# Fewer Vector-engine drains around the one-hot mask builds

A Trainium2 kernel in raw Bass, reviewed for correctness before it was run.

## The reference

~~~python
import numpy as np
import jax
import jax.numpy as jnp
def _softmax(x, axis=-1):
    return jax.nn.softmax(x, axis=axis)
def _gelu(x):
    return jax.nn.gelu(x, approximate=True)
def _silu(x):
    return jax.nn.silu(x)
def _sigmoid(x):
    return jax.nn.sigmoid(x)
def _layernorm(x, axis=-1, eps=1e-05):
    m = jnp.mean(x, axis=axis, keepdims=True)
    v = jnp.var(x, axis=axis, keepdims=True)
    return (x - m) / jnp.sqrt(v + eps)
def _scatter_add(tgt, idx, src, axis=0):
    return tgt.at[idx].add(src)
def _segment_sum(src, seg, n):
    return jax.ops.segment_sum(src, seg, n)
kernel_name = 'mk_dlrm_tower_d1_rec_r8_0af57e'
def setup_inputs(seed: int=0):
    np.random.seed(seed)
    _w = jnp.asarray
    def _rec_inputs():
        import jax
        import jax.numpy as jnp
        _tk = jax.random.key(seed)
        ids = jnp.stack([jax.random.randint(jax.random.fold_in(_tk, 200 + f), (2048,), 0, v, jnp.int32) for f, v in enumerate([1000, 12500, 1250, 125000, 1000, 12500, 1250, 1250, 1000, 12500, 12500, 12500, 1000, 1250, 1000, 1000, 12500, 12500, 1250, 12500, 1250, 1250, 1250, 1000, 1250, 1250, 1000])], axis=1)
        tbl_0 = 0.05 * jax.random.normal(jax.random.fold_in(_tk, 500 + 0), (1000, 128), jnp.float32)
        tbl_1 = 0.05 * jax.random.normal(jax.random.fold_in(_tk, 500 + 1), (12500, 128), jnp.float32)
        tbl_2 = 0.05 * jax.random.normal(jax.random.fold_in(_tk, 500 + 2), (1250, 128), jnp.float32)
        tbl_3 = 0.05 * jax.random.normal(jax.random.fold_in(_tk, 500 + 3), (125000, 128), jnp.float32)
        tbl_4 = 0.05 * jax.random.normal(jax.random.fold_in(_tk, 500 + 4), (1000, 128), jnp.float32)
        tbl_5 = 0.05 * jax.random.normal(jax.random.fold_in(_tk, 500 + 5), (12500, 128), jnp.float32)
        tbl_6 = 0.05 * jax.random.normal(jax.random.fold_in(_tk, 500 + 6), (1250, 128), jnp.float32)
        tbl_7 = 0.05 * jax.random.normal(jax.random.fold_in(_tk, 500 + 7), (1250, 128), jnp.float32)
        tbl_8 = 0.05 * jax.random.normal(jax.random.fold_in(_tk, 500 + 8), (1000, 128), jnp.float32)
        tbl_9 = 0.05 * jax.random.normal(jax.random.fold_in(_tk, 500 + 9), (12500, 128), jnp.float32)
        tbl_10 = 0.05 * jax.random.normal(jax.random.fold_in(_tk, 500 + 10), (12500, 128), jnp.float32)
        tbl_11 = 0.05 * jax.random.normal(jax.random.fold_in(_tk, 500 + 11), (12500, 128), jnp.float32)
        tbl_12 = 0.05 * jax.random.normal(jax.random.fold_in(_tk, 500 + 12), (1000, 128), jnp.float32)
        tbl_13 = 0.05 * jax.random.normal(jax.random.fold_in(_tk, 500 + 13), (1250, 128), jnp.float32)
        tbl_14 = 0.05 * jax.random.normal(jax.random.fold_in(_tk, 500 + 14), (1000, 128), jnp.float32)
        tbl_15 = 0.05 * jax.random.normal(jax.random.fold_in(_tk, 500 + 15), (1000, 128), jnp.float32)
        tbl_16 = 0.05 * jax.random.normal(jax.random.fold_in(_tk, 500 + 16), (12500, 128), jnp.float32)
        tbl_17 = 0.05 * jax.random.normal(jax.random.fold_in(_tk, 500 + 17), (12500, 128), jnp.float32)
        tbl_18 = 0.05 * jax.random.normal(jax.random.fold_in(_tk, 500 + 18), (1250, 128), jnp.float32)
        tbl_19 = 0.05 * jax.random.normal(jax.random.fold_in(_tk, 500 + 19), (12500, 128), jnp.float32)
        tbl_20 = 0.05 * jax.random.normal(jax.random.fold_in(_tk, 500 + 20), (1250, 128), jnp.float32)
        tbl_21 = 0.05 * jax.random.normal(jax.random.fold_in(_tk, 500 + 21), (1250, 128), jnp.float32)
        tbl_22 = 0.05 * jax.random.normal(jax.random.fold_in(_tk, 500 + 22), (1250, 128), jnp.float32)
        tbl_23 = 0.05 * jax.random.normal(jax.random.fold_in(_tk, 500 + 23), (1000, 128), jnp.float32)
        tbl_24 = 0.05 * jax.random.normal(jax.random.fold_in(_tk, 500 + 24), (1250, 128), jnp.float32)
        tbl_25 = 0.05 * jax.random.normal(jax.random.fold_in(_tk, 500 + 25), (1250, 128), jnp.float32)
        tbl_26 = 0.05 * jax.random.normal(jax.random.fold_in(_tk, 500 + 26), (1000, 128), jnp.float32)
        _rk = jax.random.fold_in(_tk, 7)
        r_bottom_mlp_out = 4.13588e-05 + 0.999923 * jax.random.normal(jax.random.fold_in(_rk, 101), (2048, 128), jnp.float32)
        W_top1 = 0.0405887 * jax.random.normal(jax.random.fold_in(_tk, 801), (607, 512), jnp.float32)
        W_top2 = 0.0441942 * jax.random.normal(jax.random.fold_in(_tk, 802), (512, 256), jnp.float32)
        W_top3 = 0.0625 * jax.random.normal(jax.random.fold_in(_tk, 803), (256, 1), jnp.float32)
        b_top1 = jnp.zeros((512,), jnp.float32)
        b_top2 = jnp.zeros((256,), jnp.float32)
        return (r_bottom_mlp_out, ids, tbl_0, tbl_1, tbl_2, tbl_3, tbl_4, tbl_5, tbl_6, tbl_7, tbl_8, tbl_9, tbl_10, tbl_11, tbl_12, tbl_13, tbl_14, tbl_15, tbl_16, tbl_17, tbl_18, tbl_19, tbl_20, tbl_21, tbl_22, tbl_23, tbl_24, tbl_25, tbl_26, W_top1, b_top1, W_top2, b_top2, W_top3)
    r_bottom_mlp_out, ids, tbl_0, tbl_1, tbl_2, tbl_3, tbl_4, tbl_5, tbl_6, tbl_7, tbl_8, tbl_9, tbl_10, tbl_11, tbl_12, tbl_13, tbl_14, tbl_15, tbl_16, tbl_17, tbl_18, tbl_19, tbl_20, tbl_21, tbl_22, tbl_23, tbl_24, tbl_25, tbl_26, W_top1, b_top1, W_top2, b_top2, W_top3 = _rec_inputs()
    def _L0_rec_setup():
        import jax, jax.numpy as jnp
        import numpy as np
        NUM_FEATURES = 27
        def _tril_indices(F):
            idx = []
            for i in range(F):
                for j in range(i):
                    idx.append(i * F + j)
            return np.asarray(idx, dtype=np.int32)
        TRIL_IDX = _tril_indices(NUM_FEATURES)
        key = jax.random.key(seed)
        k1, k2 = jax.random.split(key)
        B, F, D = (8192, NUM_FEATURES, 128)
        features = jax.random.normal(k1, (B, F, D), dtype=jnp.float32)
        bottom_mlp_out = jax.random.normal(k2, (B, D), dtype=jnp.float32)
        return {'features': features, 'bottom_mlp_out': bottom_mlp_out}
    _L0_rec_all = _L0_rec_setup()
    _L0_rec_in = {k: v for k, v in _L0_rec_all.items() if k in ()}
    del _L0_rec_all
    return {'r_bottom_mlp_out': r_bottom_mlp_out, 'ids': ids, 'tbl_0': tbl_0, 'tbl_1': tbl_1, 'tbl_2': tbl_2, 'tbl_3': tbl_3, 'tbl_4': tbl_4, 'tbl_5': tbl_5, 'tbl_6': tbl_6, 'tbl_7': tbl_7, 'tbl_8': tbl_8, 'tbl_9': tbl_9, 'tbl_10': tbl_10, 'tbl_11': tbl_11, 'tbl_12': tbl_12, 'tbl_13': tbl_13, 'tbl_14': tbl_14, 'tbl_15': tbl_15, 'tbl_16': tbl_16, 'tbl_17': tbl_17, 'tbl_18': tbl_18, 'tbl_19': tbl_19, 'tbl_20': tbl_20, 'tbl_21': tbl_21, 'tbl_22': tbl_22, 'tbl_23': tbl_23, 'tbl_24': tbl_24, 'tbl_25': tbl_25, 'tbl_26': tbl_26, 'W_top1': W_top1, 'b_top1': b_top1, 'W_top2': W_top2, 'b_top2': b_top2, 'W_top3': W_top3}
def reference(r_bottom_mlp_out, ids, tbl_0, tbl_1, tbl_2, tbl_3, tbl_4, tbl_5, tbl_6, tbl_7, tbl_8, tbl_9, tbl_10, tbl_11, tbl_12, tbl_13, tbl_14, tbl_15, tbl_16, tbl_17, tbl_18, tbl_19, tbl_20, tbl_21, tbl_22, tbl_23, tbl_24, tbl_25, tbl_26, W_top1, b_top1, W_top2, b_top2, W_top3):
    import jax
    import jax.numpy as jnp
    def _L0_rec_ref(features, bottom_mlp_out):
        import jax, jax.numpy as jnp
        import numpy as np
        NUM_FEATURES = 27
        def _tril_indices(F):
            idx = []
            for i in range(F):
                for j in range(i):
                    idx.append(i * F + j)
            return np.asarray(idx, dtype=np.int32)
        TRIL_IDX = _tril_indices(NUM_FEATURES)
        B = features.shape[0]
        F = features.shape[1]
        interactions = jnp.einsum('bfd,bgd->bfg', features, features)
        interactions = interactions.reshape(B, F * F)
        x = interactions[:, TRIL_IDX]
        return jnp.concatenate([bottom_mlp_out, x], axis=1)
    e = jnp.stack([tbl_0[ids[:, 0]], tbl_1[ids[:, 1]], tbl_2[ids[:, 2]], tbl_3[ids[:, 3]], tbl_4[ids[:, 4]], tbl_5[ids[:, 5]], tbl_6[ids[:, 6]], tbl_7[ids[:, 7]], tbl_8[ids[:, 8]], tbl_9[ids[:, 9]], tbl_10[ids[:, 10]], tbl_11[ids[:, 11]], tbl_12[ids[:, 12]], tbl_13[ids[:, 13]], tbl_14[ids[:, 14]], tbl_15[ids[:, 15]], tbl_16[ids[:, 16]], tbl_17[ids[:, 17]], tbl_18[ids[:, 18]], tbl_19[ids[:, 19]], tbl_20[ids[:, 20]], tbl_21[ids[:, 21]], tbl_22[ids[:, 22]], tbl_23[ids[:, 23]], tbl_24[ids[:, 24]], tbl_25[ids[:, 25]], tbl_26[ids[:, 26]]], axis=1)
    z = _L0_rec_ref(e, r_bottom_mlp_out)
    z = z.reshape(z.shape[0], -1)
    h = jnp.concatenate([z, r_bottom_mlp_out], axis=1)
    h = jnp.maximum(h @ W_top1 + b_top1, 0.0)
    h = jnp.maximum(h @ W_top2 + b_top2, 0.0)
    y = h @ W_top3
    return y
_drawn_inputs = setup_inputs
def setup_inputs(seed=0):
    import zlib
    import numpy as np
    out = dict(_drawn_inputs(seed))
    spreads = {'b_top1': (0.0, 0.1), 'b_top2': (0.0, 0.1)}
    factors = {'tbl_0': 4.814,
     'tbl_1': 5.115,
     'tbl_2': 4.435,
     'tbl_3': 4.078,
     'tbl_4': 4.742,
     'tbl_5': 4.479,
     'tbl_6': 4.946,
     'tbl_7': 4.196,
     'tbl_8': 4.596,
     'tbl_9': 4.935,
     'tbl_10': 4.397,
     'tbl_11': 4.657,
     'tbl_12': 4.541,
     'tbl_13': 4.353,
     'tbl_14': 4.649,
     'tbl_15': 4.95,
     'tbl_16': 4.77,
     'tbl_17': 4.954,
     'tbl_18': 4.184,
     'tbl_19': 4.291,
     'tbl_20': 4.373,
     'tbl_21': 4.833,
     'tbl_22': 4.613,
     'tbl_23': 4.921,
     'tbl_24': 4.393,
     'tbl_25': 4.892,
     'tbl_26': 4.622}
    for name, (base, spread) in spreads.items():
        noise = np.random.default_rng([zlib.crc32(name.encode()), seed]).standard_normal(out[name].shape)
        drawn = base * np.exp(spread * noise) if base else spread * noise
        out[name] = jnp.asarray(drawn.astype(out[name].dtype))
    for name, factor in factors.items():
        out[name] = (out[name] * factor).astype(out[name].dtype)
    return out
~~~

## The kernel before

This version passed the check below.

~~~python
import concourse.bass as bass
from concourse import mybir
from contextlib import ExitStack
B = 2048
F = 27
D = 128
VOCAB = [1000, 12500, 1250, 125000, 1000, 12500, 1250, 1250, 1000, 12500, 12500, 12500, 1000, 1250,
         1000, 1000, 12500, 12500, 1250, 12500, 1250, 1250, 1250, 1000, 1250, 1250, 1000]
N1, N2 = 512, 256
PAIRS = F * (F - 1) // 2
ROWS = 125
SMALLEST = [f for f in range(F) if VOCAB[f] == 8 * ROWS]
NEXT = [f for f in range(F) if VOCAB[f] == 10 * ROWS]
HOT_TABLES = SMALLEST[:4] + NEXT[:1] + SMALLEST[4:6] + NEXT[1:2] + SMALLEST[6:]
HOT = len(HOT_TABLES)
GATHERED_TABLES = [f for f in range(F) if f not in HOT_TABLES]
GATHERED = len(GATHERED_TABLES)
ORDER = HOT_TABLES + GATHERED_TABLES
CHUNKS = [VOCAB[f] // ROWS for f in HOT_TABLES]
HALF = 128
HALVES = B // HALF
TILE = 2 * HALF
WINDOW = 4
WIDE = WINDOW * HALF
OWN = [[(0, 1)], [(2, 3), (4,)], [(5, 6), (7,)], [(8, 9)]]
PARTS = 2
MASKS = 5
SLOTS = 2
STAGES = 3
PAD = 32
PACK = 2
GRAM_ROWS = (PACK - 1) * PAD + F - 1
COLUMNS = 64
STRIPS = 128 // COLUMNS
STRIP = 16
SET = STRIPS * STRIP
SETS = HALF // SET
X_CHUNKS = 3
WEIGHT_LOADS = 6 + X_CHUNKS
SPLIT = 112
Y_COLUMNS = 32
Y_STRIPS = 128 // Y_COLUMNS
def spread(count, most):
    n = -(-count // most)
    sizes = [count // n + (i < count % n) for i in range(n)]
    return [(sum(sizes[:i]), size) for i, size in enumerate(sizes)]
GROUPS = spread(GATHERED, 4)
NG = len(GROUPS)
RING = 2 * NG
BLOCKS = [(F - X_CHUNKS - 3 * r, F - 1 - 3 * r) for r in range(-(-(F - 1) // X_CHUNKS))]
BLOCK_ROW = [sum(n for _, n in BLOCKS[:r]) for r in range(len(BLOCKS))]
X_ROWS = [sum(n for i, n in BLOCKS if i + c > 0) for c in range(X_CHUNKS)]
assert max(X_ROWS) <= 128
LAST = HALVES - 1
TILES = HALVES // 2
UNITS = TILES + 1
BANKS = 3
def used(n, b):
    return (n - b + BANKS - 1) // BANKS
LOOKUPS = [(ks, 0, m + 1) for m in range(WINDOW) for ks in OWN[m] if len(ks) == 2]
FRONT = len(LOOKUPS)
AFTER = []
for h in range(LAST):
    AFTER.append([len(LOOKUPS) + i for i in range(len(OWN[h % WINDOW]))])
    LOOKUPS += [(ks, h + 1, min(WINDOW, LAST - h)) for ks in OWN[h % WINDOW]]
ENTRIES = [CHUNKS[ks[0]] * len(ks) // 2 for ks, _, _ in LOOKUPS]
def entries_to(n):
    return sum(ENTRIES[:n])
def owner(entry):
    return max(n for n in range(len(LOOKUPS)) if entries_to(n) <= entry)
def lookup_fills(n):
    return [("lookup", n, k) for k in LOOKUPS[n][0]]
LATE = {ks[0]: m for m in range(WINDOW) for ks in OWN[m] if len(ks) == 1}
SPLITS = [k for k in range(HOT) if k not in LATE] + list(LATE)
EXTRA = [[k for k, m in LATE.items() if h <= m] for h in range(max(LATE.values()) + 1)]
EXTRA_IDS = [(h, k) for h, ks in enumerate(EXTRA) for k in ks]
def groups_of(h):
    return range(NG + (h < len(EXTRA)))
FRONT_ORDER = [("lookup", 0), ("lookup", 1), ("transpose", 0, 0), ("transpose", 0, 1), ("lookup", 2),
               ("transpose", 0, 2), ("transpose", 0, 3), ("transpose", 0, 4), ("transpose", 0, 5), ("lookup", 3)]
assert FRONT == 4 and NG == 5
FILLS = []
for what in FRONT_ORDER:
    FILLS += lookup_fills(what[1]) if what[0] == "lookup" else [what]
FRONT_FILLS = len(FILLS)
for h in range(HALVES):
    if h > 0:
        FILLS += [("transpose", h, g) for g in groups_of(h)]
    if h < LAST:
        for n in AFTER[h]:
            FILLS += lookup_fills(n)
NUMBER = {what: n for n, what in enumerate(FILLS)}
def transpose_fill(h, g):
    return NUMBER["transpose", h, g]
def lookup_fill(n, k):
    return NUMBER["lookup", n, k]
def on_scalar(fill):
    return fill < FRONT_FILLS or fill % 2 == 1
def unit_columns(u):
    if u < TILES - 1:
        return u % 2, 0, TILE
    return (TILES - 1) % 2, (u - TILES + 1) * HALF, HALF
def build(nc, tables, idx_d, hot_ids_d, bottom_d, w1_d, wa_d, wb_d, b1_d, w2_d, b2_d, w3_d, ident_d, rowid_d, out_d):
    fp32, i32 = mybir.dt.float32, mybir.dt.int32
    f32r = mybir.dt.float32r
    ALU = mybir.AluOpType
    ACT = mybir.ActivationFunctionType
    ctx = ExitStack()
    with ctx:
        def sb(name, shape, dt):
            return ctx.enter_context(nc.sbuf_tensor(name, shape, dt))
        def ps(name, shape):
            return ctx.enter_context(nc.psum_tensor(name, shape, fp32))
        def sem(name):
            return ctx.enter_context(nc.semaphore(name))
        idx = sb("idx", [128, HALVES * GATHERED + len(EXTRA_IDS)], i32)
        rows = sb("rows", [128, 2, GATHERED * D], fp32)
        eT = sb("eT", [128, HALF, PAD], fp32)
        eH = sb("eH", [128, HOT, WIDE], fp32)
        pairs = sb("pairs", [128, (F - 1) * HALF], fp32)
        x = sb("x", [128, 2, 2, X_CHUNKS * HALF], fp32)
        bottom = sb("bottom", [128, 2, TILE], fp32)
        parts = [sb(f"parts{k}", [128, PARTS, CHUNKS[k] * D], f32r) for k in range(HOT)]
        mask = sb("mask", [128, MASKS, 2 * WIDE], f32r)
        hot_i = sb("hot_i", [128, SLOTS, 2 * WIDE], i32)
        rowid = sb("rowid", [128, 8 + 10], fp32)
        ident = sb("ident", [128, 128], fp32)
        w1 = sb("w1", [128, X_CHUNKS + 1, N1], fp32)
        w2 = sb("w2", [128, N1 // 128, N2], fp32)
        w3 = sb("w3", [128, N2 // 128, Y_COLUMNS], fp32)
        b1 = sb("b1", [128, N1 // 128], fp32)
        b2 = sb("b2", [128, N2 // 128], fp32)
        h1 = sb("h1", [128, N1 // 128, TILE], fp32)
        wb = h1[:, 0:N1 // TILE, :].rearrange("p m s -> p (m s)")
        h2 = sb("h2", [128, N2 // 128, TILE], fp32)
        y = sb("y", [128, TILE // Y_STRIPS], fp32)
        col_bank = [ps(f"col_bank{b}", [128, 512]) for b in range(BANKS)]
        gram_bank = [ps(f"gram_bank{b}", [128, STRIP // PACK, 32 * PACK]) for b in range(BANKS)]
        mlp_bank = [ps(f"mlp_bank{b}", [128, 2, TILE]) for b in range(2)]
        extra_gathered = [sem(f"extra_gathered{h}") for h in range(len(EXTRA))]
        idx_loaded = sem("idx_loaded")
        gathered = [sem(f"gathered{s}") for s in range(RING)]
        rowid_loaded = sem("rowid_loaded")
        ident_loaded = sem("ident_loaded")
        weights_loaded = sem("weights_loaded")
        w1_summed = sem("w1_summed")
        pads_cleared = sem("pads_cleared")
        table_loaded = [sem(f"table_loaded{s}") for s in range(STAGES)]
        high_made = sem("high_made")
        low_made = sem("low_made")
        hot_ids_loaded = [sem(f"hot_ids_loaded{s}") for s in range(SLOTS)]
        masks_made = sem("masks_made")
        masks_used = sem("masks_used")
        col_full = [sem(f"col_full{b}") for b in range(BANKS)]
        col_copied = [sem(f"col_copied{b}") for b in range(BANKS)]
        hot_copied = sem("hot_copied")
        gram_full = [sem(f"gram_full{b}") for b in range(BANKS)]
        gram_copied = [sem(f"gram_copied{b}") for b in range(BANKS)]
        x_loaded = [sem(f"x_loaded{p}") for p in range(2)]
        last_x_loaded = sem("last_x_loaded")
        bottom_loaded = [sem(f"bottom_loaded{p}") for p in range(2)]
        l1_full = sem("l1_full")
        h1_made = sem("h1_made")
        l2_full = sem("l2_full")
        h2_made = sem("h2_made")
        l3_full = sem("l3_full")
        y_made = sem("y_made")
        y_stored = sem("y_stored")
        def rows_of(h, g):
            first, size = GROUPS[g]
            return rows[:, h % 2, first * D:(first + size) * D]
        def stage_of(k):
            at = SPLITS.index(k) % STAGES * 8 * D
            return pairs[:, at:at + CHUNKS[k] * D]
        def extra_row(h, k):
            at = (h % 2 * len(LATE) + list(LATE).index(k)) * D
            return h1[:, 2:4, :].rearrange("p m s -> p (m s)")[:, at:at + D]
        def row_of(k, c):
            at = c if CHUNKS[k] == 8 else 8 + c
            return rowid[0:ROWS, at:at + 1]
        def gathered_count(h, g):
            n = h * NG + g
            return 16 * sum(GROUPS[k % NG][1] for k in range(n % RING, n + 1, RING))
        def transposed(h, g):
            n = transpose_fill(h, g)
            if g == NG:
                ks = EXTRA[h]
                step = ks[1] - ks[0] if len(ks) == 2 else 1
                return eT[:, :, ks[0]:ks[-1] + 1:step], \
                    col_bank[n % BANKS][:, 0:len(ks) * HALF].rearrange("p (f s) -> p s f", s=HALF)
            return eT[:, :, HOT + GROUPS[g][0]:HOT + GROUPS[g][0] + GROUPS[g][1]], \
                col_bank[n % BANKS][:, 0:GROUPS[g][1] * HALF].rearrange("p (f s) -> p s f", s=HALF)
        def looked_up(n, k):
            _, _, wide = LOOKUPS[n]
            first = (WINDOW - wide) * HALF if n < FRONT else 0
            return eH[:, k, first:first + wide * HALF], col_bank[lookup_fill(n, k) % BANKS][:, 0:wide * HALF]
        def pairs_of(s, t, j):
            a = s * SET + t * STRIP
            return pairs[0:F - 1, :].rearrange("p (g s) -> p g s", s=HALF)[:, :, a + j:a + STRIP:PACK]
        def gram_of(b, t, j):
            row = COLUMNS * t + PAD * j
            return gram_bank[b][row:row + F - 1, :, j * (F - 1):(j + 1) * (F - 1)].rearrange("p q g -> p g q")
        def x_block(h, r):
            (i, n), row = BLOCKS[r], BLOCK_ROW[r]
            c = max(0, 1 - i)
            return x[row:row + n, h // 2 % 2, h % 2, c * HALF:X_CHUNKS * HALF], \
                pairs[0:n, (i + c - 1) * HALF:(i + X_CHUNKS - 1) * HALF]
        def layer1_out(u, m):
            if u == TILES:
                return (*col_bank, gram_bank[1].rearrange("p q g -> p (q g)"))[m][:, 0:HALF]
            _, at, size = unit_columns(u)
            return mlp_bank[m // 2][:, m % 2, at:at + size]
        def layer2_out(u, m):
            if u == TILES:
                return gram_bank[2].rearrange("p q g -> p (q g)")[:, m * HALF:(m + 1) * HALF]
            _, at, size = unit_columns(u)
            return mlp_bank[0][:, m, at:at + size]
        def layer3_out(u):
            _, _, size = unit_columns(u)
            if u == TILES:
                return gram_bank[0].rearrange("p q g -> p (q g)")[:, 0:size // Y_STRIPS]
            return mlp_bank[1][:, 0, 0:size // Y_STRIPS]
        block = ctx.enter_context(nc.Block())
        @block.gpsimd
        def _(pool):
            pool.wait_ge(idx_loaded, 16)
            for h in range(HALVES):
                for g, (first, size) in enumerate(GROUPS):
                    before = h * NG + g - RING
                    if before >= 0:
                        n = transpose_fill(before // NG, before % NG)
                        pool.wait_ge(col_full[n % BANKS], n // BANKS + 1)
                    if h >= 2 and g == 0:
                        last = (h - 1) * SETS - 1
                        pool.wait_ge(gram_full[last % BANKS], last // BANKS + 1)
                    for i in range(size):
                        f = first + i
                        pool.indirect_dma_start(
                            out=rows_of(h, g)[:, i * D:(i + 1) * D], out_offset=None, in_=tables[GATHERED_TABLES[f]],
                            in_offset=bass.IndirectOffsetOnAxis(ap=idx[:, h * GATHERED + f:h * GATHERED + f + 1], axis=0),
                        ).then_inc(gathered[(h * NG + g) % RING], 16)
                if h < len(EXTRA):
                    if h >= 2:
                        n = transpose_fill(h - 2, NG)
                        pool.wait_ge(col_full[n % BANKS], n // BANKS + 1)
                    for k in EXTRA[h]:
                        at = HALVES * GATHERED + EXTRA_IDS.index((h, k))
                        pool.indirect_dma_start(
                            out=extra_row(h, k), out_offset=None, in_=tables[HOT_TABLES[k]],
                            in_offset=bass.IndirectOffsetOnAxis(ap=idx[:, at:at + 1], axis=0),
                        ).then_inc(extra_gathered[h], 16)
            for b in range(BANKS):
                pool.wait_ge(gram_copied[b], STRIPS * used(HALVES * SETS, b))
            for r in range(2, len(BLOCKS), 3):
                out, src = x_block(LAST, r)
                pool.dma_start(out, src).then_inc(last_x_loaded, 16)
        @block.sync
        def _(sp):
            def load_table(k):
                src = tables[HOT_TABLES[k]].rearrange("(p c) d -> p (c d)", c=CHUNKS[k])
                for a, b in ((0, SPLIT), (SPLIT, ROWS)):
                    sp.dma_start(stage_of(k)[a:b, :], src[a:b, :]).then_inc(table_loaded[SPLITS.index(k) % STAGES], 16)
            def load_hot_ids(n):
                ks, _, wide = LOOKUPS[n]
                size = len(ks) * wide * HALF
                if n >= SLOTS:
                    sp.wait_ge(masks_made, entries_to(n - SLOTS + 1))
                src = hot_ids_d[n:n + 1, 0:size]
                sp.dma_start(hot_i[:, n % SLOTS, 0:size], src.broadcast_to([128, size])).then_inc(hot_ids_loaded[n % SLOTS], 16)
            def load_bottom(t):
                if t >= 2:
                    sp.wait_ge(l1_full, 2 * (t - 1))
                sp.dma_start(bottom[:, t % 2, :], bottom_d[:, t * TILE:(t + 1) * TILE]).then_inc(bottom_loaded[t % 2], 16)
            def load_x(h, blocks):
                for b in range(BANKS):
                    sp.wait_ge(gram_copied[b], STRIPS * used((h + 1) * SETS, b))
                for r in blocks:
                    out, src = x_block(h, r)
                    sp.dma_start(out, src).then_inc(x_loaded[h % 2], 16)
            def store_y(t):
                sp.wait_ge(y_made, UNITS if t == TILES - 1 else t + 1)
                parts_of_y = 2 if t == TILES - 1 else 1
                out = out_d[:, t * TILE:(t + 1) * TILE].rearrange("a (h c s) -> c (a h) s", h=parts_of_y, c=Y_STRIPS)
                src = y[0:128:Y_COLUMNS, :].rearrange("c (h s) -> c h s", h=parts_of_y)
                sp.dma_start(out, src).then_inc(y_stored, 16)
            sp.dma_start(idx[:, :], idx_d).then_inc(idx_loaded, 16)
            load_table(SPLITS[0])
            load_hot_ids(0)
            sp.dma_start(rowid[:, :], rowid_d).then_inc(rowid_loaded, 16)
            load_table(SPLITS[1])
            load_table(SPLITS[2])
            load_hot_ids(1)
            sp.dma_start(ident[:, :], ident_d).then_inc(ident_loaded, 16)
            for i in range(STAGES, HOT):
                sp.wait_ge(low_made, i - 1 if i == HOT - 1 else i - STAGES + 1)
                load_table(SPLITS[i])
                if i in (4, 6):
                    load_hot_ids(i // 2)
            load_hot_ids(FRONT)
            sp.dma_start(w1[:, X_CHUNKS, :], wa_d).then_inc(weights_loaded, 16)
            sp.dma_start(wb, wb_d).then_inc(weights_loaded, 16)
            for c in range(X_CHUNKS):
                sp.dma_start(w1[0:X_ROWS[c], c, :], w1_d[0:X_ROWS[c], c * N1:(c + 1) * N1]).then_inc(weights_loaded, 16)
            sp.dma_start(w2[:, :, :], w2_d.rearrange("(c p) n -> p c n", p=128)).then_inc(weights_loaded, 16)
            sp.dma_start(w3[:, :, :].rearrange("p c m -> p (c m)"), w3_d).then_inc(weights_loaded, 16)
            sp.dma_start(b1[:, :], b1_d).then_inc(weights_loaded, 16)
            sp.dma_start(b2[:, :], b2_d).then_inc(weights_loaded, 16)
            for n in range(FRONT + 1, AFTER[1][0] + 1):
                load_hot_ids(n)
            for h in range(HALVES):
                if h % 2 == 0:
                    load_bottom(h // 2)
                    if h >= 4:
                        store_y(h // 2 - 2)
                load_x(h, range(0, len(BLOCKS), 3) if h == LAST else range(len(BLOCKS)))
                if h + 1 < LAST:
                    for n in AFTER[h + 1][1:] + (AFTER[h + 2][:1] if h + 2 < LAST else []):
                        load_hot_ids(n)
            store_y(TILES - 2)
            store_y(TILES - 1)
            sp.wait_ge(y_stored, 16 * TILES)
        @block.scalar
        def _(act):
            def make_high(k):
                i = SPLITS.index(k)
                act.wait_ge(table_loaded[i % STAGES], 32 * (i // STAGES) + 32)
                nc.scalar.activation(parts[k][0:ROWS, 0, :], stage_of(k)[0:ROWS, :], ACT.Copy).then_inc(high_made, 1)
            def copy_lookup(n):
                for k in LOOKUPS[n][0]:
                    fill = lookup_fill(n, k)
                    if on_scalar(fill):
                        act.wait_ge(col_full[fill % BANKS], fill // BANKS + 1)
                        out, src = looked_up(n, k)
                        nc.scalar.activation(out, src, ACT.Copy).then_inc(col_copied[fill % BANKS], 1)
            def copy_transposed(h, g):
                fill = transpose_fill(h, g)
                if on_scalar(fill):
                    act.wait_ge(col_full[fill % BANKS], fill // BANKS + 1)
                    out, src = transposed(h, g)
                    nc.scalar.activation(out, src, ACT.Copy).then_inc(col_copied[fill % BANKS], 1)
            def place_hot(h, m):
                ks = [k for k in sum(OWN[m], ()) if h >= len(EXTRA) or k not in EXTRA[h]]
                at, first, last = (h - m - 1) % WINDOW * HALF, ks[0], ks[-1] + 1
                return nc.scalar.activation(eT[:, :, first:last].rearrange("p s f -> p f s"),
                                            eH[:, first:last, at:at + HALF], ACT.Copy)
            def place_early(h):
                for b in range(BANKS):
                    act.wait_ge(gram_full[b], used(h * SETS, b))
                for m in range(WINDOW):
                    if m != (h - 1) % WINDOW:
                        place_hot(h, m)
            def place_late(h):
                for n in AFTER[h - 1]:
                    for k in LOOKUPS[n][0]:
                        fill = lookup_fill(n, k)
                        act.wait_ge(col_copied[fill % BANKS], fill // BANKS + 1)
                place_hot(h, (h - 1) % WINDOW).then_inc(hot_copied, 1)
            def copy_pairs(h):
                if h > 0:
                    act.wait_ge(x_loaded[(h - 1) % 2], 16 * len(BLOCKS) * ((h - 1) // 2 + 1))
                else:
                    act.wait_ge(low_made, HOT)
                for s in range(SETS):
                    n = h * SETS + s
                    act.wait_ge(gram_full[n % BANKS], n // BANKS + 1)
                    for j in range(PACK):
                        last = nc.scalar.activation(pairs_of(s, 1, j), gram_of(n % BANKS, 1, j), ACT.Copy)
                    last.then_inc(gram_copied[n % BANKS], 1)
            def relu1(u, b):
                _, at, size = unit_columns(u)
                act.wait_ge(l1_full, 2 * u + b + 1)
                if u == 0 and b == 0:
                    act.wait_ge(w1_summed, 1)
                for m in range(2 * b, 2 * b + 2):
                    last = nc.scalar.activation(h1[:, m, at:at + size], layer1_out(u, m), ACT.Relu, bias=b1[:, m:m + 1])
                last.then_inc(h1_made, 1)
            def relu2(u):
                _, at, size = unit_columns(u)
                act.wait_ge(l2_full, u + 1)
                for m in range(2):
                    last = nc.scalar.activation(h2[:, m, at:at + size], layer2_out(u, m), ACT.Relu, bias=b2[:, m:m + 1])
                last.then_inc(h2_made, 1)
            def copy_y(u):
                _, at, size = unit_columns(u)
                act.wait_ge(l3_full, u + 1)
                if u > 0:
                    act.wait_ge(y_stored, 16 * min(u, TILES - 1))
                nc.scalar.activation(y[:, at // Y_STRIPS:(at + size) // Y_STRIPS], layer3_out(u), ACT.Copy).then_inc(y_made, 1)
            for k in SPLITS[0:3]:
                make_high(k)
            copy_lookup(0)
            for k in SPLITS[3:6]:
                make_high(k)
            copy_lookup(1)
            copy_transposed(0, 0)
            copy_transposed(0, 1)
            for k in SPLITS[6:8]:
                make_high(k)
            copy_lookup(2)
            for g in (2, 3, 4, 5):
                copy_transposed(0, g)
            for k in LATE:
                make_high(k)
            for m in range(WINDOW):
                for n in [n for n in range(FRONT) if LOOKUPS[n][0] in OWN[m]]:
                    if n == FRONT - 1:
                        copy_lookup(n)
                    for k in LOOKUPS[n][0]:
                        fill = lookup_fill(n, k)
                        act.wait_ge(col_copied[fill % BANKS], fill // BANKS + 1)
                last = place_hot(0, m)
            last.then_inc(hot_copied, 1)
            act.wait_ge(weights_loaded, 16 * WEIGHT_LOADS)
            copy_pairs(0)
            place_early(1)
            for n in AFTER[0]:
                copy_lookup(n)
            place_late(1)
            for h in range(1, HALVES):
                for g in groups_of(h):
                    copy_transposed(h, g)
                if h % 2 == 0 and h >= 4:
                    copy_y(h // 2 - 2)
                copy_pairs(h)
                if h % 2 == 0:
                    relu1(h // 2 - 1, 0)
                elif h >= 3:
                    relu2(h // 2 - 1)
                if h < LAST:
                    place_early(h + 1)
                    for n in AFTER[h]:
                        copy_lookup(n)
                    place_late(h + 1)
                if h % 2 == 0:
                    relu1(h // 2 - 1, 1)
            for b in range(BANKS):
                act.wait_ge(gram_copied[b], STRIPS * used(HALVES * SETS, b))
            for r in range(1, len(BLOCKS), 3):
                out, src = x_block(LAST, r)
                nc.scalar.dma_start(out, src).then_inc(x_loaded[LAST % 2], 16)
            copy_y(TILES - 2)
            relu1(TILES - 1, 0)
            relu1(TILES - 1, 1)
            relu2(TILES - 1)
            for m in range(N1 // 128):
                act.wait_ge(l1_full, 2 * TILES + m + 1)
                nc.scalar.activation(h1[:, m, HALF:TILE], layer1_out(TILES, m), ACT.Relu, bias=b1[:, m:m + 1])\
                    .then_inc(h1_made, 1)
            relu2(TILES)
            for u in range(TILES - 1, UNITS):
                copy_y(u)
        @block.vector
        def _(dve):
            nc.vector.memset(eT[:, :, F:PAD], 0.0).then_inc(pads_cleared, 1)
            def make_masks(n, part=slice(None)):
                ks, _, wide = LOOKUPS[n]
                size = wide * HALF
                dve.wait_ge(hot_ids_loaded[n % SLOTS], 16 * (n // SLOTS) + 16)
                for c in range(ENTRIES[n])[part]:
                    entry = entries_to(n) + c
                    if entry >= MASKS:
                        old = owner(entry - MASKS)
                        at = entry - MASKS - entries_to(old)
                        if at < ENTRIES[old] - 1:
                            dve.wait_ge(masks_used, entries_to(old) - old + at + 1)
                        else:
                            fill = lookup_fill(old, LOOKUPS[old][0][-1])
                            dve.wait_ge(col_full[fill % BANKS], fill // BANKS + 1)
                    ids = hot_i[0:ROWS, n % SLOTS, 0:len(ks) * size]
                    if len(ks) == 2:
                        last = nc.vector.tensor_scalar(mask[0:ROWS, entry % MASKS, 0:2 * size], ids, row_of(ks[0], c), None,
                                                       ALU.is_equal)
                    else:
                        for i in range(2):
                            last = nc.vector.tensor_scalar(mask[0:ROWS, entry % MASKS, i * size:(i + 1) * size], ids,
                                                           row_of(ks[0], 2 * c + i), None, ALU.is_equal)
                    last.then_inc(masks_made, 1)
                    dve.drain()
            def copy_lookup(n):
                for k in LOOKUPS[n][0]:
                    fill = lookup_fill(n, k)
                    if not on_scalar(fill):
                        dve.wait_ge(col_full[fill % BANKS], fill // BANKS + 1)
                        dve.wait_ge(hot_copied, LOOKUPS[n][1])
                        out, src = looked_up(n, k)
                        nc.vector.tensor_copy(out, src).then_inc(col_copied[fill % BANKS], 1)
            def copy_transposed(h, g):
                fill = transpose_fill(h, g)
                if not on_scalar(fill):
                    dve.wait_ge(col_full[fill % BANKS], fill // BANKS + 1)
                    out, src = transposed(h, g)
                    nc.vector.tensor_copy(out, src).then_inc(col_copied[fill % BANKS], 1)
            def copy_pairs(h):
                if h > 0:
                    dve.wait_ge(x_loaded[(h - 1) % 2], 16 * len(BLOCKS) * ((h - 1) // 2 + 1))
                for s in range(SETS):
                    n = h * SETS + s
                    dve.wait_ge(gram_full[n % BANKS], n // BANKS + 1)
                    for j in range(PACK):
                        last = nc.vector.tensor_copy(pairs_of(s, 0, j), gram_of(n % BANKS, 0, j))
                    last.then_inc(gram_copied[n % BANKS], 1)
            dve.wait_ge(rowid_loaded, 16)
            def make_low(k):
                dve.wait_ge(high_made, SPLITS.index(k) + 1)
                nc.vector.tensor_tensor(parts[k][0:ROWS, 1, :], stage_of(k)[0:ROWS, :],
                                        parts[k][0:ROWS, 0, :].bitcast(fp32), ALU.subtract).then_inc(low_made, 1)
            for n in range(FRONT):
                for k in LOOKUPS[n][0]:
                    make_low(k)
                make_masks(n)
            def make_entries(first, end):
                for n in range(FRONT, len(LOOKUPS)):
                    a, b = max(first, entries_to(n)), min(end, entries_to(n + 1))
                    if a < b:
                        make_masks(n, slice(a - entries_to(n), b - entries_to(n)))
            def masks_behind_gram(h):
                n = AFTER[h][0]
                pair_used = entries_to(n + 1) + MASKS
                make_entries(entries_to(n) + MASKS, pair_used)
                copy_lookup(n)
                for single in AFTER[h][1:]:
                    make_entries(pair_used, entries_to(single + 1) + MASKS)
                    copy_lookup(single)
            for k in LATE:
                make_low(k)
            ahead = entries_to(FRONT) + MASKS
            make_entries(entries_to(FRONT), ahead - 2)
            copy_pairs(0)
            make_entries(ahead - 2, ahead)
            masks_behind_gram(0)
            dve.wait_ge(weights_loaded, 16 * WEIGHT_LOADS)
            nc.vector.tensor_tensor(w1[:, X_CHUNKS, :], w1[:, X_CHUNKS, :], wb, ALU.add).then_inc(w1_summed, 1)
            for h in range(1, HALVES):
                for g in groups_of(h):
                    copy_transposed(h, g)
                copy_pairs(h)
                if h < LAST:
                    masks_behind_gram(h)
        @block.tensor
        def _(pe):
            def fill_free(fill):
                if fill >= BANKS:
                    pe.wait_ge(col_copied[fill % BANKS], fill // BANKS)
            def look_up(n):
                ks, _, wide = LOOKUPS[n]
                size, chunks = wide * HALF, CHUNKS[ks[0]]
                for k in ks:
                    fill_free(lookup_fill(n, k))
                    if n < FRONT or k in LATE and n == AFTER[LATE[k]][1]:
                        pe.wait_ge(low_made, SPLITS.index(k) + 1)
                for c in range(chunks):
                    entry = entries_to(n) + c * len(ks) // 2
                    if len(ks) == 2 or c % 2 == 0:
                        pe.wait_ge(masks_made, entry + 1)
                    for i, k in enumerate(ks):
                        fill = lookup_fill(n, k)
                        at = (i if len(ks) == 2 else c % 2) * size
                        for part in range(PARTS):
                            last = nc.tensor.matmul(
                                col_bank[fill % BANKS][:, 0:size], parts[k][0:ROWS, part, c * D:(c + 1) * D],
                                mask[0:ROWS, entry % MASKS, at:at + size], start=(c == 0 and part == 0),
                                stop=(c == chunks - 1 and part == PARTS - 1))
                        if c == chunks - 1:
                            last.then_inc(col_full[fill % BANKS], 1)
                    if c < chunks - 1 and (len(ks) == 2 or c % 2 == 1):
                        last.then_inc(masks_used, 1)
            def transpose(h, g):
                fill = transpose_fill(h, g)
                if g == NG:
                    pe.wait_ge(extra_gathered[h], 16 * len(EXTRA[h]))
                    sources = [extra_row(h, k) for k in EXTRA[h]]
                else:
                    pe.wait_ge(gathered[(h * NG + g) % RING], gathered_count(h, g))
                    sources = [rows_of(h, g)[:, i * D:(i + 1) * D] for i in range(GROUPS[g][1])]
                fill_free(fill)
                for i, src in enumerate(sources):
                    last = nc.tensor.transpose(col_bank[fill % BANKS][:, i * HALF:(i + 1) * HALF], src, ident[:, :])
                last.then_inc(col_full[fill % BANKS], 1)
            def multiply_pairs(h):
                for g in groups_of(h)[-3:]:
                    fill = transpose_fill(h, g)
                    pe.wait_ge(col_copied[fill % BANKS], fill // BANKS + 1)
                pe.wait_ge(hot_copied, h + 1)
                for s in range(SETS):
                    n = h * SETS + s
                    if n >= BANKS:
                        pe.wait_ge(gram_copied[n % BANKS], STRIPS * (n // BANKS))
                    for q in range(STRIP // PACK):
                        for t in range(STRIPS):
                            a = s * SET + t * STRIP + q * PACK
                            last = nc.tensor.matmul(
                                gram_bank[n % BANKS][COLUMNS * t:COLUMNS * t + GRAM_ROWS, q, 0:PACK * (F - 1)],
                                eT[:, a:a + PACK, :].rearrange("p s f -> p (s f)")[:, 0:GRAM_ROWS],
                                eT[:, a:a + PACK, 1:F], start=True, stop=True)
                    last.then_inc(gram_full[n % BANKS], 1)
            def layer1(u, blocks):
                buf, at, size = unit_columns(u)
                for m in blocks:
                    if m == 0:
                        for half in ((0, 1) if u < TILES - 1 else (0,)):
                            pe.wait_ge(x_loaded[half], 16 * len(BLOCKS) * (u + 1))
                        pe.wait_ge(bottom_loaded[buf], 16 * (u // 2 + 1))
                        if u > 0:
                            pe.wait_ge(h2_made, u)
                    if m == 2 and u > 0:
                        pe.wait_ge(y_made, u)
                    nc.tensor.matmul(layer1_out(u, m), w1[:, X_CHUNKS, m * 128:(m + 1) * 128], bottom[:, buf, at:at + size],
                                     start=True, stop=False)
                    for c in range(X_CHUNKS):
                        k = X_ROWS[c]
                        last = nc.tensor.matmul(layer1_out(u, m).rearrange("p (h s) -> p h s", s=HALF),
                                                w1[0:k, c, m * 128:(m + 1) * 128],
                                                x[0:k, buf, at // HALF:(at + size) // HALF, c * HALF:(c + 1) * HALF],
                                                start=False, stop=(c == X_CHUNKS - 1))
                    if m % 2 == 1:
                        last.then_inc(l1_full, 1)
            def last_layer1_bottom():
                pe.wait_ge(gram_copied[1], STRIPS * used(HALVES * SETS, 1))
                for m in range(N1 // 128):
                    nc.tensor.matmul(layer1_out(TILES, m), w1[:, X_CHUNKS, m * 128:(m + 1) * 128],
                                     bottom[:, (TILES - 1) % 2, HALF:TILE], start=True, stop=False)
            def last_layer1_pairs():
                direct = sum(1 for r in range(len(BLOCKS)) if r % 3 != 2)
                pe.wait_ge(x_loaded[LAST % 2], 16 * (len(BLOCKS) * (TILES - 1) + direct))
                pe.wait_ge(last_x_loaded, 16 * (len(BLOCKS) - direct))
                for m in range(N1 // 128):
                    for c in range(X_CHUNKS):
                        k = X_ROWS[c]
                        last = nc.tensor.matmul(layer1_out(TILES, m), w1[0:k, c, m * 128:(m + 1) * 128],
                                                x[0:k, (TILES - 1) % 2, 1, c * HALF:(c + 1) * HALF],
                                                start=False, stop=(c == X_CHUNKS - 1))
                    last.then_inc(l1_full, 1)
            def layer2(u):
                _, at, size = unit_columns(u)
                pe.wait_ge(h1_made, 2 * u + (2 if u < TILES else 4))
                for m in range(N2 // 128):
                    for c in range(N1 // 128):
                        last = nc.tensor.matmul(layer2_out(u, m), w2[:, c, m * 128:(m + 1) * 128],
                                                h1[:, c, at:at + size], start=(c == 0), stop=(c == N1 // 128 - 1))
                last.then_inc(l2_full, 1)
            def layer3(u):
                _, at, size = unit_columns(u)
                pe.wait_ge(h2_made, u + 1)
                part = size // Y_STRIPS
                for c in range(N2 // 128):
                    for t in range(Y_STRIPS):
                        last = nc.tensor.matmul(layer3_out(u)[t * Y_COLUMNS:(t + 1) * Y_COLUMNS, :], w3[:, c, :],
                                                h2[:, c, at + t * part:at + (t + 1) * part],
                                                start=(c == 0), stop=(c == N2 // 128 - 1))
                last.then_inc(l3_full, 1)
            for what, *which in FRONT_ORDER:
                if what == "lookup":
                    look_up(*which)
                else:
                    if which[1] == 0:
                        pe.wait_ge(ident_loaded, 16)
                    transpose(*which)
            pe.wait_ge(pads_cleared, 1)
            multiply_pairs(0)
            for n in AFTER[0]:
                look_up(n)
            for h in range(1, LAST):
                for g in groups_of(h):
                    transpose(h, g)
                if h % 2 == 0:
                    if h >= 4:
                        layer3(h // 2 - 2)
                    if h == 2:
                        pe.wait_ge(weights_loaded, 16 * WEIGHT_LOADS)
                        pe.wait_ge(w1_summed, 1)
                    layer1(h // 2 - 1, range(2))
                elif h >= 3:
                    layer2(h // 2 - 1)
                multiply_pairs(h)
                for n in AFTER[h]:
                    look_up(n)
                if h % 2 == 0:
                    layer1(h // 2 - 1, range(2, 4))
            for g in range(NG):
                transpose(LAST, g)
            layer2(TILES - 2)
            multiply_pairs(LAST)
            layer3(TILES - 2)
            layer1(TILES - 1, range(4))
            last_layer1_bottom()
            layer2(TILES - 1)
            last_layer1_pairs()
            layer2(TILES)
            layer3(TILES - 1)
            layer3(TILES)
def kernel(**inputs):
    import numpy as np
    import concourse.bacc as bacc
    from concourse.bass_utils import run_bass_kernel_spmd
    nc = bacc.Bacc("TRN2", target_bir_lowering=False, num_devices=1)
    arrays = {}
    def put(name, a):
        a = np.ascontiguousarray(a)
        arrays[name] = a
        return nc.dram_tensor(name, a.shape, mybir.dt.from_np(a.dtype), kind="ExternalInput").ap()
    ids = np.asarray(inputs["ids"])
    w_top1 = np.asarray(inputs["W_top1"])
    w1_pairs = np.zeros((max(X_ROWS), X_CHUNKS, N1), w_top1.dtype)
    for (first, n), row in zip(BLOCKS, BLOCK_ROW):
        for i in range(max(first, 1), first + X_CHUNKS):
            for j in range(i):
                a, b = max(ORDER[i], ORDER[j]), min(ORDER[i], ORDER[j])
                w1_pairs[row + j, i - first] = w_top1[D + a * (a - 1) // 2 + b]
    hot_ids = np.zeros((len(LOOKUPS), 2 * WIDE), ids.dtype)
    for n, (ks, first, wide) in enumerate(LOOKUPS):
        part = ids[first * HALF:(first + wide) * HALF, [HOT_TABLES[k] for k in ks]]
        hot_ids[n, 0:part.size] = part.T.reshape(-1)
    w_top3 = np.asarray(inputs["W_top3"])
    w3_padded = np.zeros((128, N2 // 128, Y_COLUMNS), w_top3.dtype)
    w3_padded[:, :, 0] = w_top3.reshape(N2 // 128, 128).T
    gather_ids = ids[:, GATHERED_TABLES].reshape(HALVES, HALF, GATHERED).transpose(1, 0, 2)
    extra_ids = [ids[h * HALF:(h + 1) * HALF, [HOT_TABLES[k]]] for h, k in EXTRA_IDS]
    row_ids = [np.arange(128 * c, dtype=np.float32).reshape(128, c) for c in (8, 10)]
    tables = [put(f"in_tbl_{f}", inputs[f"tbl_{f}"]) for f in range(F)]
    args = [
        put("in_gather_ids", np.concatenate([gather_ids.reshape(HALF, -1)] + extra_ids, axis=1)),
        put("in_hot_ids", hot_ids),
        put("in_bottom", np.asarray(inputs["r_bottom_mlp_out"]).T),
        put("in_w1_pairs", w1_pairs.reshape(-1, X_CHUNKS * N1)),
        put("in_w1_bottom_a", w_top1[0:D]),
        put("in_w1_bottom_b", w_top1[D + PAIRS:]),
        put("in_b1", np.asarray(inputs["b_top1"]).reshape(N1 // 128, 128).T),
        put("in_w2", inputs["W_top2"]),
        put("in_b2", np.asarray(inputs["b_top2"]).reshape(N2 // 128, 128).T),
        put("in_w3", w3_padded.reshape(128, -1)),
        put("in_identity", np.eye(128, dtype=np.float32)),
        put("in_row_of_chunk", np.concatenate(row_ids, axis=1)),
    ]
    out = nc.dram_tensor("out_y", (1, B), mybir.dt.float32, kind="ExternalOutput").ap()
    build(nc, tables, *args, out)
    r = run_bass_kernel_spmd(nc, [arrays], core_ids=[0])
    return r.results[0]["out_y"].reshape(B, 1)
~~~

## The change

The Vector engine builds one-hot masks that TensorE multiplies with the resident hot tables, and until now it drained its pipeline after every mask entry. The change keeps that drain only for the front lookups, so steady-state masks can issue back to back between the PSUM copies. One explicit drain after the last low-part subtractions separates their reads of the staged tables in `pairs` from the first Gram copies, which write the same bytes. Every other ordering is left to the existing semaphores.

~~~diff
--- before.py
+++ after.py
@@ -474,9 +474,10 @@
                         for i in range(2):
                             last = nc.vector.tensor_scalar(mask[0:ROWS, entry % MASKS, i * size:(i + 1) * size], ids,
                                                            row_of(ks[0], 2 * c + i), None, ALU.is_equal)
                     last.then_inc(masks_made, 1)
-                    dve.drain()
+                    if n < FRONT:
+                        dve.drain()
             def copy_lookup(n):
                 for k in LOOKUPS[n][0]:
                     fill = lookup_fill(n, k)
                     if not on_scalar(fill):
@@ -522,8 +523,9 @@
                     make_entries(pair_used, entries_to(single + 1) + MASKS)
                     copy_lookup(single)
             for k in LATE:
                 make_low(k)
+            dve.drain()
             ahead = entries_to(FRONT) + MASKS
             make_entries(entries_to(FRONT), ahead - 2)
             copy_pairs(0)
             make_entries(ahead - 2, ahead)
~~~

## The check

The check is the build for the chip, then a run in the instruction-level simulator with its race detector on. The run must end, and the outputs must be finite and agree with the reference within bounds. The ways it can end:

A. it passes
B. a data race: two accesses to the same memory (SBUF, PSUM or DRAM) that nothing orders, a PSUM bank conflict among them
C. a semaphore race: a wait that different increments can meet, or an increment or clear that is not ordered with a wait and can change what the wait sees
D. deadlock or hang: instructions wait on each other for ever, whether the build finds the cycle, the simulator stops, or the run times out
E. NaN or inf turns up in an output or on the way
F. wrong values: finite, but they differ from the reference by more than the check allows
G. a read of memory that was never written or still holds another tile's data, or an access out of bounds
H. the build refuses the kernel: no space, an operand or instruction that the hardware rules do not allow, or a check of the builder such as low-precision accumulation
I. the chip stops the program with an error

## The review, before the run

Only Vector-engine ordering changes. The review therefore lists each pair of overlapping Vector accesses that a removed drain could have separated and looks for what orders it now. The Trainium skill's VectorE page warns that same-engine program order does not make a dependent access safe, so program order alone is not accepted.

**`pairs` as staging, then as Gram output (riskiest).** `make_low` reads `stage_of(k)`, which lies in `pairs`, and `copy_pairs(0)` writes `pairs[0:26]`. No semaphore wait on the Vector queue covers its own reads. Formerly the drains inside `make_entries(entries_to(FRONT), ahead - 2)` did. Now `dve.drain()` follows `for k in LATE: make_low(k)`. These are the last two staging reads, and only mask builds sit between it and `copy_pairs(0)`. ScalarE's staging reads and the table DMAs are ordered by `high_made`, which `make_low` waits on. ScalarE's own strips wait on `low_made, HOT`.

**Mask slots, write after write.** Entry e reuses the slot of e-5.
- Each lookup increments `masks_used` ENTRIES-1 times, and the last entry is covered by `col_full`.
- The front has four lookups of 8 entries, which gives 28 increments.
- Entry 37 replaces entry 32 (lookup 4, position 0) and waits for 32-4+0+1 = 29, which is exactly the increment after that entry's matmuls.
- Entry 36 replaces 31, the last of lookup 3, and waits on `col_full` of that lookup's second fill.
- TensorE had already waited `masks_made, entry + 1`. The chain old write, matmul, new write therefore closes without a drain.

**Mask visibility to TensorE.** `last.then_inc(masks_made, 1)` sits on the writing instruction. For single tables the first of two `tensor_scalar` calls has no increment. The old drain came after the second call's increment, so it never separated that pair. `copy_pairs` uses the same pattern, undrained.

**`hot_i`.** The refill for lookup n waits `masks_made >= entries_to(n - 1)`, so every mask of lookup n-2 is made. The reader waits on its slot's own `hot_ids_loaded`. Safe.

**`eH`.** A Vector write of table k is followed by ScalarE's explicit `col_copied` wait in `place_late`, then by `hot_copied`. The next Vector write to k comes four halves later, after `dve.wait_ge(hot_copied, LOOKUPS[n][1])`. Safe.

**`eT`.** TensorE waits on the last three fills' `col_copied`, one per bank and cumulative. Its next transposes follow `multiply_pairs` in order, and their `col_full` gates the next Vector write. The pad memset touches columns 27 to 31 only. Safe.

**`pairs` across halves.** The chain is Vector write, `gram_copied`, sync DMA, `x_loaded`, Vector write. `copy_pairs(h)` waits for all blocks of h-1. Safe.

**PSUM.** Column-bank and Gram-bank reuse is gated by `col_copied` and `gram_copied`. Vector and ScalarE read different partition halves of a Gram bank, rows 0 to 63 and 64 to 127. No drain took part in this.

**`w1` and `wb`.** One in-place add after `weights_loaded`, consumed behind `w1_summed`. Safe.

**Semaphores and progress.** No count changed. Consecutive undrained increments from one engine already existed in `low_made` and `high_made`. On `col_copied`, ScalarE and Vector alternate after the front, and the next fill of a bank waits for the previous copy. Removing drains removes waiting, and the added drain depends only on earlier Vector work, so no new cycle is possible.

**Numerics, shapes, space.** No operand, dtype or allocation changed, and there is no new read of unwritten memory.

The place that deserves the least trust is the `pairs` handover, because its ordering now rests on one drain. That drain stands after the last staging read and before the first overwrite, which is where it is needed.

Chances: A 91%, B 5%, C 1%, D 1%, E 0.3%, F 0.7%, G 0.3%, H 0.4%, I 0.3%.

Forecast: A.

## The result

The version passed the check.

## An earlier try

An earlier version of this change failed with a data race:

~~~text
RaceCondition: Single-core race (core 0)
WRITE(pairs) without proper synchronization with prior op READ(pairs) which is DVE instruction #42, but this WRITE is only synchronized with DVE instructions through #41.
Prior Instruction I-2045 : DVE TensorTensor wait:S[high_made]>=9 out=[dt.float32r@parts4_set+1280:[[2560, 125], [1, 1280]]] in=[dt.float32@pairs_set+2048:[[3328, 125], [1, 1280]], dt.float32@parts4_set:[[2560, 125], [1, 1280]]] op=AluOpType.subtract  update:S[low_made]++1
Current Instruction I-2056 : DVE TensorCopy wait:S[gram_full0]>=1 out=[dt.float32@pairs_set:[[3328, 26], [128, 26], [2, 8]]] in=[dt.float32@gram_bank0_set:[[512, 26], [1, 26], [64, 8]]] 
~~~

From that version to this one:

~~~diff
--- before.py
+++ after.py
@@ -524,6 +524,7 @@
                     copy_lookup(single)
             for k in LATE:
                 make_low(k)
+            dve.drain()
             ahead = entries_to(FRONT) + MASKS
             make_entries(entries_to(FRONT), ahead - 2)
             copy_pairs(0)
~~~

## Which parts matter

Each of these was run through the same check:

- the change without its part at lines 478 to 478 (from `dve.drain()`) of the kernel before: passed the check
- the change without its part at lines 526 to 526 (from `ahead = entries_to(FRONT) + MASKS`) of the kernel before: failed with a data race ("RaceCondition: Single-core race (core 0) / WRITE(pairs) without proper synchronization with prior op READ(pairs) which is DVE instruction #42, but this WRITE is only synchronized with DVE instructions through #41. / Prior Instruction I-2045 : DVE TensorTensor wait:S[high_made]>=9 out=[dt.float32r@parts4_set+1280:[[2560, 125], [1, 1280]]] in=[dt.float32@pairs_set+2048:[[3328, 125], [1, 1280]], dt.float32@parts4_set:[[2560, 125], [1, 1280]]] op=AluOpType.subtract  update:S[low_made]++1")

## Why

The handover of `pairs` decides this case. During the front, `pairs` holds the staged tables: `stage_of(k)` starts at `SPLITS.index(k) % STAGES * 8 * D`. `SPLITS` is 0, 1, 2, 3, 5, 6, 8, 9, 4, 7. Table 4 is therefore ninth, in stage 2, at column 2048, and table 7 is tenth, at column 0. Each is 1280 columns wide. `copy_pairs(0)` then writes 26 partitions of `pairs` in 26 blocks with a step of 128 columns, so its writes fall inside both ranges.

Without the added drain, the Vector queue's first Gram copy carries only `gram_full0>=1`. Tracing back what that semaphore proves:

- TensorE raises it in `multiply_pairs(0)`, after all four front lookups. The last of these waited for `masks_made` 32.
- On the Vector queue, the 32nd mask (entry 31) is instruction 1 + 4 × (2 + 8) = 41: one memset, then four rounds of two subtractions and eight masks, with drains left out of the count.
- `hot_copied` reaches back no further. The last table load waits for `low_made` 8.
- TensorE waits for `low_made` of tables 4 and 7 only in `AFTER[1][1]` and `AFTER[2][1]`, both after Gram 0.

Knowledge therefore stops at #41, and `make_low(4)` is #42. The message in the earlier try says exactly this: "DVE instruction #42, but this WRITE is only synchronized with DVE instructions through #41". Its operands fit too: `wait:S[high_made]>=9` and `pairs_set+2048`. By the same count table 7's subtraction is #43 and is equally uncovered, though the report names only #42.

In the kernel before, entries 32 to 34, built by `make_entries(entries_to(FRONT), ahead - 2)`, each ended in a drain, so the copy was ordered by accident of position. The new condition `if n < FRONT` removes those drains, and the line `dve.drain()` after the `LATE` loop puts one back at the right place. The run without that part failed with this race, and the full version passed. The other part-run, which keeps a drain after every mask, also passed.

ScalarE's half of the Gram copies was never exposed, because its `copy_pairs(0)` waits on `low_made, HOT`.

The other drains could go because semaphores already close each reuse:

- **Mask slots.** Entry 37 takes the slot of entry 32 and waits for `masks_used` 29. The front gives 4 × 7 = 28 increments, so the 29th comes after the matmuls of entry 32. Entry 36 takes the slot of 31 and waits on `col_full`. TensorE in turn waited for `masks_made`, so old write, read and new write form a chain. A wait one lower would let a mask be overwritten while TensorE reads it (not run).
- **`hot_i`.** The refill waits `masks_made, entries_to(n - SLOTS + 1)`, so every mask that reads the old ids is finished.
- **`pairs` between halves.** Vector's `copy_pairs(h)` waits on `x_loaded` of the previous half. Those DMAs were issued after `gram_copied`, so the engine's own earlier writes are covered.

Three things are not settled. Dropping the front drains as well was not run. Replacing the added drain by a Vector wait on `low_made` was not run. No timing is shown, so the gain is unknown.

## On a chip

The pass does not show how the chip behaves with mask increments following each other without a drain. The Trainium skill, on the page "VectorE: DVE Perf Modes", warns of a trn2 bug in which high-rate semaphore increments from one engine can deadlock another, and nothing shown says whether this kernel comes near that rate.

## The review in hindsight

The forecast was right. The deciding step was to take `pairs` first, as staging and then as Gram output, and to find that the drain "stands after the last staging read and before the first overwrite". The earlier try and the part-run confirm that this one line separates a pass from a race.

One sentence is too broad: "No semaphore wait on the Vector queue covers its own reads." The wait on `gram_full` does cover the front subtractions, through TensorE's wait on `masks_made`. The tool's "through #41" agrees with it. Of the staging reads, only the two `LATE` subtractions lay beyond that point. The review named those two as the last staging reads; counting to #42 would have shown that they are also the ones no wait covered. The conclusion is not affected.

The mask arithmetic, 28 front increments and 29 for entry 37, agrees with the code.

## What to carry to other kernels

Before removing a drain, list every pair of same-engine accesses it stood between, including buffers that the lines around it never mention; here a drain in the mask loop guarded the reuse of `pairs`. For each pair, follow the later access's wait back through the other engines and count which instruction of its own engine that wait proves finished. On an engine other than TensorE, if the count stops short of the earlier access, even by one, keep a drain at the handover or add another ordering.
